# A change to a kernel

A Trainium2 kernel in raw Bass. Each change is traced through the code before it is run; then its result is given, and at the end why.

## The inputs

From the reference program:

~~~python
kernel_name = 'mk_flamingo_gated_d2_seqx_r8_a7bb2d'
~~~

The reference program's inputs, by name, type and shape:

~~~text
x: float32 [64, 64, 256]
ctx_2048: float32 [64, 64, 256]
g_xattn: float32 [2]
g_ffn: float32 [2]
L0_xattn_q_w: float32 [256, 2048]
L0_xattn_q_b: float32 [2048]
L0_xattn_k_w: float32 [256, 2048]
L0_xattn_k_b: float32 [2048]
L0_xattn_v_w: float32 [256, 2048]
L0_xattn_v_b: float32 [2048]
L0_xattn_ki_w: float32 [256, 2048]
L0_xattn_ki_b: float32 [2048]
L0_xattn_vi_w: float32 [256, 2048]
L0_xattn_vi_b: float32 [2048]
L0_xattn_o_w: float32 [2048, 256]
L0_xattn_o_b: float32 [256]
L0_xattn_nq_s: float32 [2048]
L0_xattn_nkt_s: float32 [2048]
L0_xattn_nki_s: float32 [2048]
L0_ffn_W: float32 [256, 256]
L0_ffn_b: float32 [256]
L0_ffn_lora_A: float32 [8, 16, 256]
L0_ffn_lora_B: float32 [8, 256, 16]
L0_ffn_gate_w: float32 [8, 256]
L0_ffn_gate_b: float32 [8]
L1_ffn_A: float32 [8, 64, 256]
L1_ffn_Bw: float32 [8, 256, 64]
L1_ffn_Wg: float32 [8, 256]
~~~

## The kernel

This version passes the check below. Parts that the changes do not touch are left out, as marked.

~~~python
from contextlib import ExitStack
import concourse.bass as bass
from concourse import mybir
F32 = mybir.dt.float32
F32R = mybir.dt.float32r
I32 = mybir.dt.int32
ALU = mybir.AluOpType
ACT = mybir.ActivationFunctionType
AXX = mybir.AxisListType.X
P = 128
BATCH, SEQ, D = 64, 64, 256
H, HD = 16, 128
INNER = H * HD
PAIRS = H // 2
DC = D // P
# ... lines 16 to 32 left out
        self.sem, self.per = sem, per
    def count(self, g, i):
        return g * self.per + (i + 1)
    def wait(self, eng, g, i):
        if not isinstance(g, int) or self.count(g, i) > 0:
            eng.wait_ge(self.sem, self.count(g, i))
class Chain:
    def __init__(self, eng, sem):
        self.eng, self.sem, self.base, self.n = eng, sem, 0, 0
    def start(self, base):
        self.base, self.n = base, 0
    def mark(self, ins):
        self.n += 1
        ins.then_inc(self.sem, 1)
    def wait(self):
        self.eng.wait_ge(self.sem, self.base + self.n)
    def link(self, ins):
        self.mark(ins)
        self.wait()
def rsqrt_guess(dve, chain, y, t, v):
    chain.link(dve.tensor_scalar(t.bitcast(I32), v.bitcast(I32), 1, None, ALU.logical_shift_right))
    chain.link(dve.tensor_scalar(y.bitcast(I32), t.bitcast(I32), -1.0, float(RSQRT_SEED), ALU.mult, ALU.add))
def rsqrt_newton(dve, chain, y, t, v, steps):
    for _ in range(steps):
        chain.link(dve.tensor_tensor(t, y, y, ALU.mult))
        chain.link(dve.scalar_tensor_tensor(out=t, in0=t, scalar=-0.5, in1=v, op0=ALU.mult, op1=ALU.mult))
        chain.link(dve.scalar_tensor_tensor(out=y, in0=t, scalar=1.5, in1=y, op0=ALU.add, op1=ALU.mult))
def moments(dve, chain, moment, var_eps, stats):
    for t in range(NT):
        chain.mark(dve.bn_aggr(moment[:, t, :], stats[:, t, :]))
    chain.wait()
    chain.link(dve.tensor_scalar(var_eps, moment[:, :, 1], LN_EPS, None, ALU.add))
def is_body(b, n):
    return isinstance(b, int) and b == n
def identity(pool, sem, ident):
    pool.memset(ident, 0.0).then_inc(sem, 1)
    pool.wait_ge(sem, 1)
    pool.affine_select(out=ident, in_=ident, compare_op=ALU.not_equal, fill=1.0, base=0,
                       pattern=[[-1, P]], channel_multiplier=1).then_inc(sem, 1)
IDENT_READY = 2
BSQ_READY = 2
PREP_USES = 2 + 2 * 10
# ... lines 75 to 81 stand in the diff
    return last
def layers(nc, stack, x, ctx, g_xattn, g_ffn, q_w, q_b, ki_w, ki_b, vi_w, vi_b, o_w, o_b, nq_s, nki_s,
           lora_w, b0, lora_a, lora_b, gate_w, gate_b, exp_a, exp_b, wg1, out, v_dram, o_dram, c_dram):
    x_t = x.rearrange("b s d -> (b s) d").rearrange("(g t p) d -> g p t d", g=NG, p=P)
    c_t = ctx.rearrange("b s d -> (b s) d").rearrange("(g t p) d -> g p t d", g=NG, p=P)
    c_pairs = ctx.rearrange("(g q t b) s d -> t q g b s d", g=NG, q=2, t=2)
    out_t = out.rearrange("b s d -> (b s) d").rearrange("(g t p) d -> g p t d", g=NG, p=P)
    def sb(name, shape, dt=F32):
        return stack.enter_context(nc.sbuf_tensor(name, shape, dt))
    def both(name, shape):
        return sb(name + "_hi", shape, F32R), sb(name + "_lo", shape, F32R)
    def sem(name):
        return stack.enter_context(nc.semaphore(name))
    def signal(name, per):
        return Signal(sem(name), per)
    ident = sb("ident", [P, P])
    ones = sb("ones", [P, P])
    tg = sb("tg", [P, 4])
    tgh = sb("tgh", [P, 1])
    obias = sb("obias", [P, D])
    bias0 = sb("bias0", [P, D])
    gbias = sb("gbias", [P, E0])
    prefer = sb("prefer", [P, NT, E0])
    vecs = sb("vecs", [P, 5 * H])
    qscale = sb("qscale", [P, H])
    qbias = sb("qbias", [P, H])
    bsq = sb("bsq", [P, 2, H])
    beta = sb("beta", [P, 2])
    gram = sb("gram", [P, 2, DC, D + 1])
    w_hi = {n: sb(f"{n}_hi", [P, DC, INNER], F32R) for n in "qk"}
    w_lo = {n: sb(f"{n}_lo", [P, DC, INNER], F32R) for n in "qk"}
    sv = sb("sv", [P, 2, 2, DC, 2 * HD], F32R)
    so = sb("so", [P, 2, 2, 2, D], F32R)
    xin = sb("xin", [P, NT, D])
    cin = sb("cin", [P, NT, D])
    xs = sb("xs", [P, DC, GT])
    cs = sb("cs", [P, DC, GT])
    xres = sb("xres", [P, NT, D])
    stats = sb("stats", [P, NT, 6])
# ... lines 121 to 132 left out
    with ExitStack() as early:
        raw = [early.enter_context(nc.sbuf_tensor(f"raw{i}", [P, INNER], F32)) for i in range(4)]
# ... lines 135 to 143 left out
    pt = sb("pt", [P, 2, 2, P])
# ... lines 145 to 148 left out
    with ExitStack() as early:
        wt = early.enter_context(nc.sbuf_tensor("wt", [P, H, D + 1], F32))
# ... lines 151 to 156 left out
    with ExitStack() as early:
        vraw = early.enter_context(nc.sbuf_tensor("vraw", [P, DC, INNER], F32))
# ... lines 159 to 173 left out
    ct = sb("ctf", [P, DC, GT])
    with ExitStack() as early:
        xa = early.enter_context(nc.sbuf_tensor("xa", [P, NT, C0 + E0], F32))
        xg = early.enter_context(nc.sbuf_tensor("xg", [P, NT, C0], F32))
        xgt = (early.enter_context(nc.sbuf_tensor("xgt_hi", [P, GT], F32R)),
               early.enter_context(nc.sbuf_tensor("xgt_lo", [P, GT], F32R)))
    with ExitStack() as early:
        hmt = (early.enter_context(nc.sbuf_tensor("hmt_hi", [P, 2, CT1, P], F32R)),
               early.enter_context(nc.sbuf_tensor("hmt_lo", [P, 2, CT1, P], F32R)))
    th = sb("th", [P, B_NT, DC, D])
    stats2 = sb("stats2", [P, NT, 6])
    moment2 = sb("moment2", [P, NT, 2])
    var_eps2 = sb("var_eps2", [P, NT])
    ntmp2 = sb("ntmp2", [P, NT])
    rstd2 = sb("rstd2", [P, NT])
    shift2 = sb("shift2", [P, NT])
    lg0 = sb("lg0", [P, NT, E0])
    work = sb("work", [P, NT, E0])
    pick = [sb(f"pick{i}", [P, NT, E0]) for i in range(2)]
    top = sb("top", [P, 2, NT])
    best = sb("best", [P, NT])
    gexp = sb("gexp", [P, NT])
    gw = sb("gw", [P, 2, NT])
    gates = sb("gates", [P, NT, E0])
    csum = sb("csum", [P, NT])
    lg1 = sb("lg1", [P, NT, E1])
    ex1 = sb("ex1", [P, NT, E1])
    coef = sb("coef", [P, NT, E1])
    gt = sb("gt", [E1, GT])
    banks = [stack.enter_context(nc.psum_tensor(f"bank{i}", [P, 512], F32)) for i in range(8)]
    o_ps, pj_ps, at_ps, pv_ps, side = banks[0:2], banks[2:4], banks[4], banks[5], banks[6:8]
    s_ident = sem("s_ident")
    s_ones = sem("s_ones")
    s_vec = sem("s_vec")
    s_gate = sem("s_gate")
    s_bias = sem("s_bias")
    s_obias = sem("s_obias")
    s_tanh = sem("s_tanh")
# ... lines 212 to 218 stand in the diff
    s_chain = sem("s_chain")
    s_vraw = sem("s_vraw")
    s_oraw = sem("s_oraw")
    s_vhi = sem("s_vhi")
    s_vlo = sem("s_vlo")
    s_ohi = sem("s_ohi")
    s_olo = sem("s_olo")
    s_vkept = [sem(f"s_vkept{i}") for i in range(2)]
    s_okept = [sem(f"s_okept{i}") for i in range(2)]
    s_late = sem("s_late")
    late_full = signal("late_full", 7)
    late_hi = signal("late_hi", 7)
    late_lo = signal("late_lo", 7)
    sv_in = [signal(f"sv_in{i}", 16 * PAIRS // 2) for i in range(2)]
    so_in = [signal(f"so_in{i}", 16 * PAIRS // 2) for i in range(2)]
    xin_in = signal("xin_in", 16)
    cin_in = signal("cin_in", 64)
    xres_in = signal("xres_in", 16)
    xres_ready = signal("xres_ready", 1)
    scales_ready = signal("scales_ready", 1)
    xn_ready = signal("xn_ready", 1)
    tr_full = signal("tr_full", NT)
    tr_read = signal("tr_read", NT)
    gr_full = signal("gr_full", NT)
    gr_read = signal("gr_read", 2 * NT)
    diag_ready = signal("diag_ready", 1)
    rk_full = signal("rk_full", 1)
    rr_ready = signal("rr_ready", 1)
    split_hi = signal("split_hi", 2)
    split_lo = signal("split_lo", 2)
    pj_full = signal("pj_full", 3 * H)
    pj_read = signal("pj_read", 3 * H)
    qk_full = signal("qk_full", H)
    l_ready = signal("l_ready", H)
    e_ready = signal("e_ready", H)
    p_ready = signal("p_ready", H)
    pt_full = signal("pt_full", H)
    pt_ready = [signal(f"pt_ready{i}", H) for i in range(2)]
# ... lines 257 to 327 left out
    for (name, i, _, read), bank in FIRST:
        HOME[name, i, 0] = banks[bank], newest[bank]
        newest[bank] = read, 0, i
    for b in range(NG):
        for name, i, part, read in SIDE:
            if part in parts_of(b):
                bank = 6 + count % 2
                HOME[name, i, b + GROUP[part]] = banks[bank], newest[bank]
# ... lines 336 to 348 left out
    for g, uses, where in END:
        for (name, i, _, read), bank in zip(uses, where):
            HOME[name, i, g] = banks[bank], newest[bank]
# ... lines 352 to 358 left out
    def turned_rows(g, t):
        if g >= NEXT:
            return [v["q"][:, 0, t * C1:(t + 1) * C1].rearrange("p (k n) -> p k n", k=CT1) for v in (w_hi, w_lo)]
# ... lines 362 to 407 left out
    def attention_parts(g, h):
        return [v["k"][:, 0, 0:GT] for v in (w_hi, w_lo)] if (g, h) == (LAST, H - 2) else [ao_hi, ao_lo]
# ... lines 410 to 415 left out
    def _(sp):
# ... lines 417 to 460 left out
            return c_dram[g] if isinstance(g, int) else c_dram[bass.ds(g, 1)].rearrange("g p n -> p (g n)")
        def keep_context(g):
            dst = turned_view(g)
            sp.wait_ge(tr_read.sem, tr_read.count(g, NT - 1))
            sp.dma_start(dst, cs[:, :, :].rearrange("p c n -> p (c n)")).then_inc(cs_kept.sem, 16)
        def load_context(g):
            if is_body(g, 0):
                sp.wait_ge(s_olo, PAIRS)
            else:
                sp.wait_ge(att_full.sem, att_full.count(g - 1, 1))
                sp.wait_ge(csum_ready.sem, csum_ready.count(g - 1, 0))
            sp.dma_start(cin2[:, :, :], view(c_t, g)).then_inc(cin2_in.sem, 16)
            src = turned_view(g)
            sp.wait_ge(cs_kept.sem, cs_kept.count(g, 15))
            sp.dma_start(ct[:, :, :].rearrange("p c n -> p (c n)"), src).then_inc(ctf_in.sem, 16)
        def load_residual(g):
            x2_ready.wait(sp, g - 1, 1)
            sp.dma_start(xres[:, :, :], view(x_t, g)).then_inc(xres_in.sem, 16)
        def store(g):
            sp.wait_ge(y_ready.sem, y_ready.count(g, 1))
            sp.dma_start(view(out_t, g), x2[:, :, :]).then_inc(out_sent.sem, 16)
        def store_half(g, j):
            sp.wait_ge(y_ready.sem, y_ready.count(g, j))
            sp.dma_start(out_t[g][:, 2 * j:2 * j + 2, :], tokens(g)[:, 2 * j:2 * j + 2, :]).then_inc(out_sent.sem, 16)
        def body(b):
            for h in range(1, H, 2):
                fetch_outputs(b, (h - 1) // 2)
                if h + 3 < H:
                    fetch_values(b, (h + 3) // 2, h)
                elif not is_body(b, NG - 1):
                    fetch_values(b, (h + 3 - H) // 2, h)
                if h == 7 and not is_body(b, 1):
                    store(b - 2)
                if h == 9 and not is_body(b, NG - 1):
                    keep_context(b + 1)
                if h == 11:
                    load_residual(b)
                if h == 13 and b + 2 < NG:
# ... lines 499 to 510 stand in the diff
        sp.dma_start(vraw[:, :, :], vi_w.rearrange("(c p) n -> p c n", p=P)).then_inc(s_vraw, 16)
        sp.dma_start(tg[:, 0:2], g_xattn.partition_broadcast(P)).then_inc(s_gate, 16)
        sp.dma_start(tg[:, 2:4], g_ffn.partition_broadcast(P)).then_inc(s_gate, 16)
        sp.dma_start(obias[:, :], o_b.partition_broadcast(P)).then_inc(s_bias, 16)
        sp.dma_start(bias0[:, :], b0.partition_broadcast(P)).then_inc(s_bias, 16)
        sp.dma_start(gbias[:, :], gate_b.partition_broadcast(P)).then_inc(s_bias, 16)
        load_residual(0)
        sp.dma_start(oraw[:, :, :], o_w.rearrange("(h p) d -> p h d", h=H)).then_inc(s_oraw, 16)
        keep_context(0)
        load_inputs(1)
        keep_values(0)
        keep_values(1)
        for h in range(H):
            if h % 2:
                keep_outputs((h - 1) // 2)
                if h == 9:
                    keep_context(1)
                if h == 13:
                    load_inputs(2)
            elif h:
                if h // 2 + 1 < PAIRS:
                    keep_values(h // 2 + 1)
                if h == H - 4:
                    load_late()
            if h >= H - 3 and h % 2:
                fetch_values(0, (h + 3 - H) // 2, h)
        load_context(0)
        body(1)
        for b in range(2, NG - 1):
            body(b)
        body(NG - 1)
        store(NEXT)
        store_half(LAST, 0)
        store_half(LAST, 1)
        out_sent.wait(sp, LAST, 31)
    @block.gpsimd
    def _(pool):
        identity(pool, s_ident, ident[:, :])
        pool.memset(ones[:, :], 1.0).then_inc(s_ones, 1)
# ... lines 550 to 560 stand in the diff
            for t in range(NT):
                last = pool.tensor_tensor(xres[:, t, :], xres[:, t, :], obias[:, :], ALU.add)
            last.then_inc(xres_ready.sem, 1)
        def with_mixture_bias(s):
            pool.wait_ge(xn1_ready.sem, xn1_ready.count(s, 0))
            if s == LAST:
                pool.wait_ge(xn_half[0], 1)
            for t in range(NT):
                last = pool.tensor_tensor(xres[:, t, :], xres[:, t, :], bias0[:, :], ALU.add)
            last.then_inc(x1b_ready.sem, 1)
        def with_context_sum(s):
            pool.wait_ge(xn2_ready.sem, xn2_ready.count(s, 0))
            if s == LAST:
                pool.wait_ge(xn_half[1], 1)
            pool.wait_ge(csum_ready.sem, csum_ready.count(s, 0))
            for t in range(NT):
                x = tokens(s)[:, t, :]
                last = pool.tensor_tensor(x, x, csum[:, t:t + 1].to_broadcast([P, D]), ALU.add)
            last.then_inc(x2c_ready.sem, 1)
        def body(b):
            with_mixture_bias(b - 1)
            with_context_sum(b - 1)
            if not is_body(b, NG):
                with_output_bias(b)
        with_output_bias(0)
        body(1)
        for b in range(2, NG - 1):
            body(b)
        body(NG - 1)
        body(NG)
    @block.scalar
    def _(act):
# ... lines 593 to 599 stand in the diff
            if p == 0:
                act.wait_ge(s_vraw, 16)
            if p >= 2:
                act.wait_ge(pj_full.sem, pj_full.count(0, 3 * (2 * p - 3) + 1))
                act.wait_ge(s_vkept[p % 2], 16 * (p // 2))
            act.activation(v_half(sv, p, 0), vraw[:, :, 2 * p * HD:2 * (p + 1) * HD], ACT.Copy).then_inc(s_vhi, 1)
        def output_high(p):
            if p == 0:
                act.wait_ge(s_oraw, 16)
            if p >= 2:
                act.wait_ge(o_full.sem, o_full.count(0, 2 * p - 3))
                act.wait_ge(s_okept[p % 2], 16 * (p // 2))
            act.activation(v_half(so, p, 0), oraw[:, 2 * p:2 * p + 2, :], ACT.Copy).then_inc(s_ohi, 1)
        def normalise(g):
            act.wait_ge(scales_ready.sem, scales_ready.count(g, 0))
            for t in range(NT):
                last = act.activation(xin[:, t, :], xin[:, t, :], ACT.Identity, scale=rstd[:, t:t + 1],
                                      bias=shift[:, t:t + 1])
            last.then_inc(xn_ready.sem, 1)
        def transposed(g, t):
            act.wait_ge(tr_full.sem, tr_full.count(g, t))
            if t == 0:
                cs_kept.wait(act, g - 1, 15)
            b = bank_of("tr", t, g)
            act.activation(xs[:, :, t * P:(t + 1) * P], b[:, 0:D].rearrange("p (c n) -> p c n", c=DC), ACT.Copy)
            act.activation(cs[:, :, t * P:(t + 1) * P],
                           b[:, D:2 * D].rearrange("p (c n) -> p c n", c=DC), ACT.Copy).then_inc(tr_read.sem, 1)
        def split_context(g):
            act.wait_ge(tr_read.sem, tr_read.count(g, NT - 1))
            pj_full.wait(act, g - 1, 3 * (H - 1) + 1)
            act.activation(ct_hi[:, :, :], cs[:, :, :], ACT.Copy).then_inc(split_hi.sem, 1)
        def split_tokens(g):
            pj_full.wait(act, g - 1, 3 * (H - 1) + 2)
            act.activation(xt_hi[:, :, :], xs[:, :, :], ACT.Copy).then_inc(split_hi.sem, 1)
        def attn_hi(g, h):
            act.wait_ge(pv_full.sem, pv_full.count(g, h))
            act.activation(attention_parts(g, h)[0][:, :], attention_bank(g, h)[:, :], ACT.Identity,
                           bias=vecs[:, 4 * H + h % H:4 * H + h % H + 1]).then_inc(ao_hi_ready.sem, 1)
        def exps(g, h):
# ... lines 639 to 646 left out
        def project(g, h, j):
# ... lines 648 to 652 left out
            elif j == 1:
# ... lines 654 to 748 left out
        def step(b, h):
            main = live(b, h)
            share(b, h, "a")
            if live(b, h - ATT_LAG):
                attn_hi(b, h - ATT_LAG)
# ... lines 754 to 759 left out
            if live(b, h - 1):
                exps(b, h - 1)
            if main:
                project(b, h, 1)
                if h == H - 1 and not is_body(b, NG - 1):
                    split_context(b + 1)
            share(b, h, "d")
            if main:
                project(b, h, 2)
                if h == H - 1 and not is_body(b, NG - 1):
                    split_tokens(b + 1)
            share(b, h, "e")
        def end():
            later_normalise(LAST, 0, xres, xn1_ready, (2, 3))
            for j in range(2):
                turned(LAST, "xt1", j, xt1_full, x2t[0], xt1_hi_ready)
            for t in range(NT):
                mixture_rows(LAST, t)
            for t in range(NT):
                expert_high(NEXT, t)
            gate_exp(LAST)
            gated_high(LAST)
            later_normalise(LAST, 1, tokens(LAST), xn2_ready, (2, 3))
            for j in range(B_NT):
                affinity(LAST, j)
            later_normalise(LAST, 2, tokens(LAST), xn3_ready, (2, 3))
            for j in range(2):
                turned(LAST, "xt3", j, xt3_full, x2t[0], xt3_hi_ready)
            turned_gates(LAST)
            expert_exp(LAST)
            for t in range(NT):
                expert_high(LAST, t)
        high_part(0)
        high_part(1)
        high_part(2)
        normalise(0)
        transposed(0, 0)
        transposed(0, 1)
# ... lines 798 to 811 stand in the diff
            step(0, h)
        for h in range(H):
            step(1, h)
        for b in range(2, NG - 1):
            for h in range(H):
                step(b, h)
        for h in range(H):
            step(LAST, h)
        exps(LAST, H - 1)
        attn_hi(LAST, H - 3)
        prob_copy(LAST, H - 2)
        expert_exp(NEXT)
        attn_hi(LAST, H - 2)
        prob_copy(LAST, H - 1)
        attn_hi(LAST, H - 1)
# ... lines 827 to 850 stand in the diff
                                     wt[:, h, c * P:D + 1], start=h == 0, stop=h == H - 1)
                if f == 3:
                    last.then_inc(s_prep, 1)
        def take(name, j, g):
            bank, before = HOME[name, j, g]
            if before is not None:
                read, group, i = before
                read.wait(pe, group, i)
            return bank
        def transposes(b, t):
            g, dst = b + 1, take("tr", t, b + 1)
            if t == 0:
                pe.wait_ge(xn_ready.sem, xn_ready.count(g, 0))
                pe.wait_ge(cin_in.sem, cin_in.count(g, 63))
                split_lo.wait(pe, g - 1, 1)
            for n, src in enumerate((xin, cin)):
                for c in range(DC):
                    last = pe.transpose(dst[:, (2 * n + c) * P:(2 * n + c + 1) * P], src[:, t, c * P:(c + 1) * P],
                                        ident[:, :])
            last.then_inc(tr_full.sem, 1)
        def gram_products(b, t):
            g = b + 1
            pe.wait_ge(tr_read.sem, tr_read.count(g, t))
            for n, src in enumerate((xs, cs)):
                dst = take("gr", 2 * t + n, g)
                for c in range(DC):
                    last = pe.matmul(dst[:, c * P:D + 1], src[:, c, t * P:(t + 1) * P],
                                     gram[:, n, c, c * P:D + 1], start=c == 0, stop=c == DC - 1)
            last.then_inc(gr_full.sem, 1)
        def norms(b):
            dst = take("rk", 0, b + 1)
            pe.wait_ge(diag_ready.sem, diag_ready.count(b + 1, 0))
            pe.matmul(dst[:, :], ones[:, :], diag[:, :, :].rearrange("p t n -> p (t n)"),
                      start=True, stop=True).then_inc(rk_full.sem, 1)
        def prob_transpose(g, h):
            pe.wait_ge(p_ready.sem, p_ready.count(g, h))
            if (g, h) == (LAST, H - 2):
                pj_read.wait(pe, g, 3 * H - 2)
# ... lines 889 to 891 left out
            for q in range(2):
                last = pe.transpose(bank[:, q * P:(q + 1) * P],
                                    prob[:, 2 * q:2 * q + 2, :].rearrange("p t l -> p (t l)"), ident[:, :])
# ... lines 895 to 946 left out
        def project(g, h, j):
# ... lines 948 to 952 left out
            for c in range(DC):
                last = three(pe, b[:, :], (w_hi[n][:, c, cols], w_lo[n][:, c, cols]), (hi[:, c, :], lo[:, c, :]),
                             start=c == 0, stop=c == DC - 1)
            last.then_inc(pj_full.sem, 1)
        def turned(s, name, j, src, full):
            dst = take(name, j, s)
            for t in range(2):
                for c in range(DC):
                    last = pe.transpose(dst[:, (t * DC + c) * P:(t * DC + c + 1) * P],
                                        src[:, 2 * j + t, c * P:(c + 1) * P], ident[:, :])
# ... lines 963 to 970 left out
        def gated_rows(s):
            dst = take("xg", 0, s)
            pe.wait_ge(xg_ready.sem, xg_ready.count(s, 0))
            for t in range(NT):
                last = pe.transpose(dst[:, t * P:(t + 1) * P], xg[:, t, :], ident[:, :])
# ... lines 976 to 989 left out
        def affinity(s, t):
# ... lines 991 to 993 left out
            elif s == LAST or t == 0:
# ... lines 995 to 1021 left out
        def gate_logits(s):
            dst = take("lg", 0, s)
            pe.wait_ge(gt_ready.sem, gt_ready.count(s, 0))
            for t in range(NT):
                last = pe.transpose(dst[:, t * E1:(t + 1) * E1], gt[:, t * P:(t + 1) * P], ident[0:E1, 0:E1])
# ... lines 1027 to 1033 left out
        def expert_turned(s, t):
            dst, rows = take("hm", t, s), chosen(s, t)
            pe.wait_ge(hm_ready.sem, hm_ready.count(s, t))
            for k in range(CT1):
                last = pe.transpose(dst[:, k * P:(k + 1) * P], rows[:, k * P:(k + 1) * P], ident[:, :])
# ... lines 1039 to 1048 left out
        def late_turned(u):
# ... lines 1050 to 1052 left out
            for src, rows, at in late_uses[u][0]:
                last = pe.transpose(dst[:, at:at + rows], src, ident[0:rows, 0:rows])
# ... lines 1055 to 1115 left out
        def step(b, h):
# ... lines 1117 to 1119 left out
            if live(b, h - ATT_LAG):
                attend(b, h - ATT_LAG)
# ... lines 1122 to 1162 left out
            for t in range(NT):
                last = mixture_lora(LAST, dst[t // 2], t)
                if t % 2:
                    last.then_inc(lora_full.sem, 1)
            awake(take("aff", 0, LAST), 4)
            pe.wait_ge(x2_ready.sem, x2_ready.count(LAST, 1))
            awake(take("aff", 0, LAST), 14)
            pe.wait_ge(scales[1].sem, scales[1].count(LAST, 0))
            awake(take("aff", 0, LAST), 3)
            for t in range(NT):
                affinity(LAST, t)
            for j in range(2):
                second_attention(LAST, j)
            for j in range(2):
                expert_out(NEXT, j)
            pe.wait_ge(scales[2].sem, scales[2].count(LAST, 0))
            awake(take("xt3", 0, LAST), 3)
            pe.wait_ge(xn_half[2], 1)
            turned(LAST, "xt3", 0, xn, xt3_full)
            pe.wait_ge(xn3_ready.sem, xn3_ready.count(LAST, 0))
            turned(LAST, "xt3", 1, xn, xt3_full)
            awake(take("gt", 0, LAST), 4)
            turned_gates(LAST)
            expert_rows(LAST, 0)
            gate_logits(LAST)
            expert_rows(LAST, 1)
            expert_rows(LAST, 2)
            expert_turned(LAST, 0)
            expert_rows(LAST, 3)
            expert_turned(LAST, 1)
            expert_out(LAST, 0, (0,))
            expert_turned(LAST, 2)
            expert_out(LAST, 0, (1,))
            expert_turned(LAST, 3)
            expert_out(LAST, 1)
        pe.wait_ge(s_ident, IDENT_READY)
        pe.wait_ge(s_vec, 80)
        pe.transpose(banks[TURN_BANKS][:, 0:5 * H], vrow[:, :], ident[0:5 * H, 0:5 * H]).then_inc(s_prep, 1)
        pe.wait_ge(s_ones, 1)
# ... lines 1202 to 1229 stand in the diff
        for t in range(NT):
            gram_products(-1, t)
        for h in range(H):
            if h == ATT_LAG:
                pe.wait_ge(s_ptzero, 1)
            step(0, h)
        for h in range(H):
            step(1, h)
        for b in range(2, NG - 1):
            for h in range(H):
                step(b, h)
        for h in range(H):
            step(LAST, h)
        scores(LAST, H - 1)
        gate_logits(NEXT)
        output(LAST, H - 4)
        attend(LAST, H - 3)
        prob_transpose(LAST, H - 2)
        attend(LAST, H - 2)
        prob_transpose(LAST, H - 1)
        output(LAST, H - 3)
        attend(LAST, H - 1)
        output(LAST, H - 2)
        output(LAST, H - 1)
        end()
    @block.vector
    def _(dve):
        chain = Chain(dve, s_chain)
        use = [0]
        def prepared(bank):
            use[0] += 1
            dve.wait_ge(s_prep, use[0])
            return banks[bank]
# ... lines 1263 to 1278 stand in the diff
                              v_half(sv, p, 0).bitcast(F32), ALU.subtract).then_inc(s_vlo, 1)
        def output_low(p):
            dve.wait_ge(s_ohi, p + 1)
            dve.tensor_tensor(v_half(so, p, 1), oraw[:, 2 * p:2 * p + 2, :], v_half(so, p, 0).bitcast(F32),
                              ALU.subtract).then_inc(s_olo, 1)
        def gram_copies(n):
            b = prepared(TURN_BANKS)
            dve.tensor_copy(gram[:, n, 0, 0:P], b[:, 0:P])
            dve.tensor_scalar(gram[:, n, 0, P:D + 1], b[:, P:D + 1], 2.0, None, ALU.mult).then_inc(s_prepev, 1)
            b = prepared(TURN_BANKS + 1)
            dve.tensor_copy(gram[:, n, 1, P:D], b[:, P:D])
            dve.tensor_scalar(gram[:, n, 1, D:D + 1], b[:, D:D + 1], 2.0, None, ALU.mult).then_inc(s_prepev, 1)
        def tile_stats(g):
            dve.wait_ge(xin_in.sem, xin_in.count(g, 15))
            for t in range(NT):
                chain.mark(dve.bn_stats(stats[:, t, :], xin[:, t, :]))
        def tile_variances():
            chain.wait()
            moments(dve, chain, moment, var_eps[:, :], stats)
            rsqrt_guess(dve, chain, rstd[:, :], nt_t[:, :], var_eps[:, :])
        def tile_scales():
            rsqrt_newton(dve, chain, rstd[:, :], nt_t[:, :], var_eps[:, :], 3)
            dve.scalar_tensor_tensor(out=shift[:, :], in0=moment[:, :, 0], scalar=-1.0, in1=rstd[:, :],
                                     op0=ALU.mult, op1=ALU.mult).then_inc(scales_ready.sem, 1)
        def gram_sums(g, t):
            dve.wait_ge(gr_full.sem, gr_full.count(g, t))
            if t > 0:
                dve.wait_ge(gr_read.sem, gr_read.count(g, 2 * t - 1))
            for n, src in enumerate((xin, cin)):
                b = bank_of("gr", 2 * t + n, g)
                dve.tensor_tensor_reduce(gram_j[:, n, :], b[:, 0:D], src[:, t, :], 1.0, b[:, D:D + 1], ALU.mult,
                                         ALU.add, sums[:, n * NT + t:n * NT + t + 1]).then_inc(gr_read.sem, 1)
        def square_norms(g):
            dve.wait_ge(gr_read.sem, gr_read.count(g, 2 * NT - 1))
            for n in range(2):
                half = slice(n * NT, (n + 1) * NT)
                chain.mark(dve.tensor_scalar(sums_b[:, half], sums[:, half], beta[:, n:n + 1],
                                             1.0 / INNER, ALU.add, ALU.mult))
# ... lines 1317 to 1320 left out
        def norm_factors():
            rsqrt_newton(dve, chain, rqk[:, :], nqk_t[:, :], sums_b[:, :], 2)
            for t in range(NT):
                last = dve.tensor_scalar(diag[:, t, :], ident[:, :], rqk[:, NT + t:NT + t + 1], None, ALU.mult)
# ... lines 1325 to 1334 left out
        def split(g, n):
            lo, hi, src = ((ct_lo, ct_hi, cs), (xt_lo, xt_hi, xs))[n]
            dve.wait_ge(split_hi.sem, split_hi.count(g, n))
            dve.tensor_tensor(lo[:, :, :], src[:, :, :], hi[:, :, :].bitcast(F32),
                              ALU.subtract).then_inc(split_lo.sem, 1)
# ... lines 1340 to 1342 left out
        def attn_lo(g, h):
# ... lines 1344 to 1346 left out
            dve.scalar_tensor_tensor(out=lo[:, :], in0=attention_bank(g, h)[:, :], scalar=vecs[:, v:v + 1],
                                     in1=hi[:, :].bitcast(F32), op0=ALU.add,
                                     op1=ALU.subtract).then_inc(ao_ready.sem, 1)
# ... lines 1350 to 1381 left out
        def turned_low(s, name, j, hi_ready, ready):
            dve.wait_ge(hi_ready.sem, hi_ready.count(s, j))
            hi, lo = [feature_major(v, j) for v in x2t]
            dve.tensor_tensor(lo, token_major(bank_of(name, j, s)), hi.bitcast(F32), ALU.subtract).then_inc(ready.sem, 1)
# ... lines 1386 to 1401 left out
        def mixture_choice(s):
# ... lines 1403 to 1407 left out
            dve.tensor_tensor(best[:, :], top[:, 1, :], top[:, 0, :], ALU.subtract).then_inc(gap_ready.sem, 1)
# ... lines 1409 to 1421 left out
        def gated_low(s):
            dve.wait_ge(xgt_hi_ready.sem, xgt_hi_ready.count(s, 0))
            dve.tensor_tensor(xgt[1][:, :], bank_of("xg", 0, s)[:, :], xgt[0][:, :].bitcast(F32),
                              ALU.subtract).then_inc(xgt_ready.sem, 1)
# ... lines 1426 to 1438 left out
        def expert_choice(s):
            dve.wait_ge(lg1_read.sem, lg1_read.count(s, 0))
            first_of_largest(coef[:, :, :], top[:, 0, :], pick[0][:, :, :])
            dve.tensor_tensor(lg1[:, :, :], coef[:, :, :], wide(top[:, 0, :]), ALU.subtract).then_inc(lg1_ready.sem, 1)
# ... lines 1443 to 1453 left out
        def expert_low(s, t):
            dve.wait_ge(hmt_hi_ready.sem, hmt_hi_ready.count(s, t))
            hi, lo = [v.rearrange("p k n -> p (k n)") for v in turned_rows(s, t)]
            dve.tensor_tensor(lo, bank_of("hm", t, s)[:, :], hi.bitcast(F32), ALU.subtract).then_inc(hmt_ready.sem, 1)
        def late_low(u):
            dve.wait_ge(late_hi.sem, late_hi.count(0, u))
            for at, n, dst in late_uses[u][1]:
                end = dve.tensor_tensor(dst[1], bank_of("late", u, 0)[:, at:at + n], dst[0].bitcast(F32), ALU.subtract)
# ... lines 1462 to 1573 left out
        def step(b, h):
# ... lines 1575 to 1581 left out
            if live(b, h - ATT_LAG):
                attn_lo(b, h - ATT_LAG)
# ... lines 1584 to 1610 left out
            mixture_choice(LAST)
            mixture_weights(LAST)
            gated_low(LAST)
            dve.wait_ge(x1b_ready.sem, x1b_ready.count(LAST, 0))
            for j in range(2):
                residual(LAST, "lora", j, lora_full, tg[:, 2:3], xres, x2_ready)
            dve.wait_ge(x2_ready.sem, x2_ready.count(LAST, 1))
            scales_at_once(LAST, 1, x)
            for t in range(NT):
                expert_low(NEXT, t)
            dve.wait_ge(x2c_ready.sem, x2c_ready.count(LAST, 0))
            for j in range(2):
                residual(LAST, "att", j, att_full, tgh[:, 0:1], x, x3_ready)
            dve.wait_ge(x3_ready.sem, x3_ready.count(LAST, 1))
            scales_at_once(LAST, 2, x)
            for j in range(2):
                residual(NEXT, "y", j, y_full, tg[:, 3:4], x2, y_ready)
            for j in range(2):
                turned_low(LAST, "xt3", j, xt3_hi_ready, xt3_ready)
            expert_logits(LAST)
            expert_choice(LAST)
            expert_scale(LAST)
            chosen_expert(LAST, 0)
            chosen_expert(LAST, 1)
            expert_low(LAST, 0)
            chosen_expert(LAST, 2)
            expert_low(LAST, 1)
            chosen_expert(LAST, 3)
            expert_low(LAST, 2)
            residual(LAST, "y", 0, y_full, tg[:, 3:4], x, y_ready)
            expert_low(LAST, 3)
            residual(LAST, "y", 1, y_full, tg[:, 3:4], x, y_ready)
        dve.tensor_copy(vecs[:, :], prepared(TURN_BANKS)[:, 0:5 * H]).then_inc(s_prepev, 1)
        dve.wait_ge(s_prepev, 1)
        chain.mark(dve.tensor_tensor(bsq[:, 0, :], vecs[:, 0:H], vecs[:, 0:H], ALU.mult))
        chain.mark(dve.tensor_tensor(bsq[:, 1, :], vecs[:, 3 * H:4 * H], vecs[:, 3 * H:4 * H], ALU.mult))
        assert chain.n == BSQ_READY
        chain.link(dve.tensor_tensor(qscale[:, :], vecs[:, H:2 * H], vecs[:, 2 * H:3 * H], ALU.mult))
        chain.mark(dve.tensor_tensor(qbias[:, :], vecs[:, 0:H], qscale[:, :], ALU.mult))
# ... lines 1650 to 1671 stand in the diff
        value_low(0)
        gram_sums(0, 2)
        gram_sums(0, 3)
        square_norms(0)
        norm_factors()
        value_low(1)
        dve.wait_ge(s_tanh, 1)
        dve.wait_ge(s_bias, 48)
        dve.tensor_scalar(obias[:, :], obias[:, :], tg[:, 0:1], None, ALU.mult).then_inc(s_obias, 1)
        chain.mark(dve.tensor_scalar(bias0[:, :], bias0[:, :], tg[:, 2:3], None, ALU.mult))
        chain.link(dve.tensor_scalar(tgh[:, :], tg[:, 1:2], 0.5, None, ALU.mult))
        for h in range(H):
            if h == ATT_LAG:
                dve.wait_ge(s_ptzero, 1)
            step(0, h)
        for b in range(1, NG):
            for h in range(H):
                step(b, h)
        probabilities(LAST, H - 2)
        logits(LAST, H - 1)
        expert_logits(NEXT)
        expert_choice(NEXT)
        prob_copy(LAST, H - 2)
        attn_lo(LAST, H - 3)
        probabilities(LAST, H - 1)
        attn_lo(LAST, H - 2)
        prob_copy(LAST, H - 1)
        expert_scale(NEXT)
        attn_lo(LAST, H - 1)
        end()
_INS = ["x", "ctx_2048", "g_xattn", "g_ffn", "L0_xattn_q_w", "L0_xattn_q_b", "L0_xattn_ki_w", "L0_xattn_ki_b",
        "L0_xattn_vi_w", "L0_xattn_vi_b", "L0_xattn_o_w", "L0_xattn_o_b", "L0_xattn_nq_s", "L0_xattn_nki_s",
        "L0_ffn_W", "L0_ffn_b", "L0_ffn_lora_A", "L0_ffn_lora_B", "L0_ffn_gate_w", "L0_ffn_gate_b",
        "L1_ffn_A", "L1_ffn_Bw", "L1_ffn_Wg"]
def build(nc, a, out):
    v_dram = nc.dram_tensor("v_scratch", (PAIRS, P, 2 * DC * 2 * HD), F32, kind="Internal").ap()
    o_dram = nc.dram_tensor("o_scratch", (PAIRS, P, 2 * 2 * D), F32, kind="Internal").ap()
    c_dram = nc.dram_tensor("c_scratch", (NG, P, DC * GT), F32, kind="Internal").ap()
    with ExitStack() as stack:
        layers(nc, stack, a["x"], a["ctx_2048"], a["g_xattn"], a["g_ffn"],
               *(a["L0_xattn_" + n] for n in ("q_w", "q_b", "ki_w", "ki_b", "vi_w", "vi_b", "o_w", "o_b",
                                              "nq_s", "nki_s")),
               *(a["L0_ffn_" + n] for n in ("W", "b", "lora_A", "lora_B", "gate_w", "gate_b")),
               *(a["L1_ffn_" + n] for n in ("A", "Bw", "Wg")), out, v_dram, o_dram, c_dram)
def kernel(**inputs):
    import numpy as _np
    import concourse.bacc as _bacc
    from concourse import mybir as _mybir
    from concourse.bass_utils import run_bass_kernel_spmd as _run
    nc = _bacc.Bacc("TRN2", target_bir_lowering=False, num_devices=1, dynamic_dma_scratch_size=DMA_SCRATCH)
    arrays, args = {}, {}
    for name in _INS:
        a = _np.ascontiguousarray(inputs[name])
        arrays[f"in_{name}_dram"] = a
        args[name] = nc.dram_tensor(f"in_{name}_dram", a.shape, _mybir.dt.from_np(a.dtype), kind="ExternalInput").ap()
    out = nc.dram_tensor("out_dram", (BATCH, SEQ, D), F32, kind="ExternalOutput").ap()
    build(nc, args, out)
    return _run(nc, [arrays], core_ids=[0]).results[0]["out_dram"]
~~~

## The check

Each version is built for the chip and then run in the instruction-level simulator with its race detector on. The run must end, and the outputs must be finite and agree with the reference within bounds. A version can fail by a data race, a semaphore race, a deadlock, NaN or inf, wrong values, a read of memory that it has not written, or a refusal by the build. The simulator fills memory that was never written with NaN and refuses most reads of bytes that still belong to an earlier tile.

## Change 1, to the kernel above

~~~diff
--- before.py
+++ after.py
@@ -75,7 +75,7 @@
 TURN_BANKS = 4
 TURN_LAG, ATT_LAG, OUT_LAG = 2, 3, 4
 POINTS = "abcde"
-DVE_LOWS, POOL_LOWS = (0, 3), (1, 2)
+LOWS = 4
 def three(pe, out, lhs, rhs, start, stop, **kw):
     for n, (a, b) in enumerate(((0, 0), (0, 1), (1, 0))):
         last = pe.matmul(out, lhs[a], rhs[b], start=start and n == 0, stop=stop and n == 2, **kw)
@@ -212,7 +212,7 @@
     s_raw = [sem(f"s_raw{i}") for i in range(4)]
     s_first = sem("s_first")
     s_whi = sem("s_whi")
-    s_wlo = {"dve": sem("s_wlo_dve"), "pool": sem("s_wlo_pool")}
+    s_wlo = sem("s_wlo")
     s_prep = sem("s_prep")
     s_prepev = sem("s_prepev")
     s_ptzero = sem("s_ptzero")
@@ -499,12 +499,11 @@
                     load_inputs(b + 2)
                 if h == 15:
                     load_context(b)
-        for c in range(DC):
-            sp.dma_start(raw[c][:, 0:INNER // 4], q_w[c * P:(c + 1) * P, 0:INNER // 4]).then_inc(s_first, 16)
+        sp.dma_start(raw[0][:, 0:INNER // 2], q_w[0:P, 0:INNER // 2]).then_inc(s_first, 16)
         for j, v in enumerate((q_b, nq_s, nki_s, ki_b, vi_b)):
             sp.dma_start(vrow[j * H:(j + 1) * H, :], v.rearrange("(h d) -> h d", h=H)).then_inc(s_vec, 16)
-        for c in range(DC):
-            sp.dma_start(raw[c][:, INNER // 4:], q_w[c * P:(c + 1) * P, INNER // 4:]).then_inc(s_raw[c], 16)
+        sp.dma_start(raw[0][:, INNER // 2:], q_w[0:P, INNER // 2:]).then_inc(s_raw[0], 16)
+        sp.dma_start(raw[1][:, :], q_w[P:2 * P, :]).then_inc(s_raw[1], 16)
         load_inputs(0)
         for c in range(DC):
             sp.dma_start(raw[2 + c][:, :], ki_w[c * P:(c + 1) * P, :]).then_inc(s_raw[2 + c], 16)
@@ -550,11 +549,6 @@
         for e in range(E0):
             pool.memset(prefer[:, :, e:e + 1], float(E0 - e)).then_inc(s_ones, 1)
         pool.memset(pt[:, :, :], 0.0).then_inc(s_ptzero, 1)
-        for i in POOL_LOWS:
-            n, c = "qk"[i // 2], i % 2
-            pool.wait_ge(s_whi, i + 1)
-            pool.tensor_tensor(w_lo[n][:, c, :], raw[i][:, :], w_hi[n][:, c, :].bitcast(F32),
-                               ALU.subtract).then_inc(s_wlo["pool"], 1)
         pool.wait_ge(s_obias, 1)
         def with_output_bias(b):
             pool.wait_ge(xres_in.sem, xres_in.count(b, 15))
@@ -593,7 +587,7 @@
         def high_part(i):
             n, c = "qk"[i // 2], i % 2
             if i == 0:
-                act.wait_ge(s_first, 32)
+                act.wait_ge(s_first, 16)
             act.wait_ge(s_raw[i], 16)
             act.activation(w_hi[n][:, c, :], raw[i][:, :], ACT.Copy).then_inc(s_whi, 1)
         def value_high(p):
@@ -798,14 +792,12 @@
         high_part(3)
         transposed(0, 2)
         transposed(0, 3)
-        act.wait_ge(s_wlo["pool"], 1)
+        act.wait_ge(s_wlo, 2)
         split_context(0)
-        act.wait_ge(s_wlo["dve"], 1)
         split_tokens(0)
         value_high(0)
         value_high(1)
-        act.wait_ge(s_wlo["dve"], len(DVE_LOWS))
-        act.wait_ge(s_wlo["pool"], len(POOL_LOWS))
+        act.wait_ge(s_wlo, LOWS)
         act.wait_ge(s_gate, 32)
         act.activation(tg[:, :], tg[:, :], ACT.Tanh).then_inc(s_tanh, 1)
         for h in range(H):
@@ -827,24 +819,23 @@
         end()
     @block.tensor
     def _(pe):
-        def turn_weight(n, f):
-            for c in range(DC):
-                i, j = 2 * n + c, 2 * f + c
-                if f == 0 and n == 0:
-                    pe.wait_ge(s_first, 32)
-                elif f <= 1:
-                    pe.wait_ge(s_raw[i], 16)
-                if j >= TURN_BANKS:
-                    pe.wait_ge(s_prepev, 2 + 10 * n + j - TURN_BANKS + 1)
-                elif n == 1:
-                    pe.wait_ge(s_prepev, 2 + j + TURN_BANKS + 1)
-                b = banks[j % TURN_BANKS]
-                for k in range(4):
-                    h = 4 * f + k
-                    last = pe.transpose(b[:, k * P:(k + 1) * P], raw[i][:, h * P:(h + 1) * P], ident[:, :])
-                last.then_inc(s_prep, 1)
+        def turn_weight(n, c, f):
+            i, j = 2 * n + c, TURN_BANKS * c + f
+            if f == 0 and i > 0:
+                pe.wait_ge(s_raw[i], 16)
+            if i == 0 and f == 0:
+                pe.wait_ge(s_first, 16)
+            if i == 0 and f == 2:
+                pe.wait_ge(s_raw[0], 16)
+            if i > 0:
+                pe.wait_ge(s_prepev, 2 + 10 * n + j - TURN_BANKS + 1 if c else 2 + TURN_BANKS + f + 1)
+            b = banks[f]
+            for k in range(4):
+                h = 4 * f + k
+                last = pe.transpose(b[:, k * P:(k + 1) * P], raw[i][:, h * P:(h + 1) * P], ident[:, :])
+            last.then_inc(s_prep, 1)
         def gram_matrix(n, f):
-            pe.wait_ge(s_prepev, 2 + 10 * n + 2 * f + 2)
+            pe.wait_ge(s_prepev, 2 + 10 * n + TURN_BANKS + f + 1)
             for c in range(DC):
                 for h in range(4 * f, 4 * f + 4):
                     last = pe.matmul(banks[TURN_BANKS + c][:, c * P:D + 1], wt[:, h, c * P:(c + 1) * P],
@@ -1202,28 +1193,25 @@
         pe.wait_ge(s_chain, BSQ_READY)
         pe.matmul(banks[TURN_BANKS + 1][:, 0:2 * H], ones[:, :], bsq[:, :, :].rearrange("p n h -> p (n h)"),
                   start=True, stop=True).then_inc(s_prep, 1)
-        turn_weight(0, 0)
-        turn_weight(0, 1)
-        gram_matrix(0, 0)
-        turn_weight(0, 2)
-        gram_matrix(0, 1)
-        turn_weight(0, 3)
-        gram_matrix(0, 2)
-        gram_matrix(0, 3)
+        for f in range(4):
+            turn_weight(0, 0, f)
+        turn_weight(0, 1, 0)
+        for f in range(4):
+            if f < 3:
+                turn_weight(0, 1, f + 1)
+            gram_matrix(0, f)
         transposes(-1, 0)
         transposes(-1, 1)
-        turn_weight(1, 0)
-        turn_weight(1, 1)
+        for f in range(4):
+            turn_weight(1, 0, f)
         transposes(-1, 2)
         transposes(-1, 3)
-        gram_matrix(1, 0)
-        turn_weight(1, 2)
-        gram_matrix(1, 1)
-        turn_weight(1, 3)
-        gram_matrix(1, 2)
-        gram_matrix(1, 3)
-        pe.wait_ge(s_wlo["dve"], len(DVE_LOWS))
-        pe.wait_ge(s_wlo["pool"], len(POOL_LOWS))
+        turn_weight(1, 1, 0)
+        for f in range(4):
+            if f < 3:
+                turn_weight(1, 1, f + 1)
+            gram_matrix(1, f)
+        pe.wait_ge(s_wlo, LOWS)
         pe.wait_ge(s_prepev, PREP_USES - 2)
         project(0, 0, 0)
         pe.wait_ge(s_prepev, PREP_USES)
@@ -1263,16 +1251,14 @@
         def bias_column(n):
             v = (0, 3)[n] * H
             dve.tensor_copy(wt[:, :, D:D + 1], vecs[:, v:v + H].unsqueeze(2))
-        def weight_copies(f):
-            for c in range(DC):
-                b = prepared((2 * f + c) % TURN_BANKS)
-                dve.tensor_copy(wt[:, 4 * f:4 * f + 4, c * P:(c + 1) * P],
-                                b[:, :].rearrange("p (h n) -> p h n", h=4)).then_inc(s_prepev, 1)
+        def weight_copy(c, f):
+            dve.tensor_copy(wt[:, 4 * f:4 * f + 4, c * P:(c + 1) * P],
+                            prepared(f)[:, :].rearrange("p (h n) -> p h n", h=4)).then_inc(s_prepev, 1)
         def low_part(i):
             n, c = "qk"[i // 2], i % 2
             dve.wait_ge(s_whi, i + 1)
             dve.tensor_tensor(w_lo[n][:, c, :], raw[i][:, :], w_hi[n][:, c, :].bitcast(F32),
-                              ALU.subtract).then_inc(s_wlo["dve"], 1)
+                              ALU.subtract).then_inc(s_wlo, 1)
         def value_low(p):
             dve.wait_ge(s_vhi, p + 1)
             dve.tensor_tensor(v_half(sv, p, 1), vraw[:, :, 2 * p * HD:2 * (p + 1) * HD],
@@ -1650,22 +1636,29 @@
         dve.tensor_reduce(beta[:, :], prepared(TURN_BANKS + 1)[:, 0:2 * H].rearrange("p (n h) -> p n h", n=2), AXX,
                           ALU.add).then_inc(s_prepev, 1)
         bias_column(0)
-        for f in range(3):
-            weight_copies(f)
+        for f in range(4):
+            weight_copy(0, f)
+        weight_copy(1, 0)
+        weight_copy(1, 1)
         tile_stats(0)
-        weight_copies(3)
+        weight_copy(1, 2)
         tile_variances()
         tile_scales()
+        weight_copy(1, 3)
         low_part(0)
+        low_part(1)
         gram_copies(0)
         bias_column(1)
-        weight_copies(0)
-        weight_copies(1)
+        for f in range(4):
+            weight_copy(0, f)
+        weight_copy(1, 0)
+        weight_copy(1, 1)
+        low_part(2)
+        weight_copy(1, 2)
         low_part(3)
-        weight_copies(2)
+        weight_copy(1, 3)
         split(0, 0)
         split(0, 1)
-        weight_copies(3)
         gram_copies(1)
         gram_sums(0, 0)
         gram_sums(0, 1)
~~~

### Trace

1. The hunks in order.
- `DVE_LOWS, POOL_LOWS` become `LOWS = 4`.
- The `s_wlo` pair becomes one semaphore.
- SP: the first q load is now one DMA of `raw[0][:, 0:1024]` on `s_first`. The rest of `raw[0]` goes on `s_raw[0]`, and all of `raw[1]` on `s_raw[1]`.
- Pool: the low-part loop for i = 1, 2 is removed.
- ACT: `s_first` is awaited at 16. `s_wlo` is awaited at 2 before both splits and at `LOWS` before the tanh.
- PE: `turn_weight(n, c, f)` handles one bank per call, with new `s_prepev` targets. `gram_matrix` gets a new target. The call order changes and one `s_wlo` wait remains.
- DVE: `weight_copy(c, f)`, `low_part` on the single semaphore, and a new call order.

2. Do the load waits cover each turned column? A call turns columns 512f to 512f+511. For i=0, f=0 and 1 read columns 0..1023 after `pe.wait_ge(s_first, 16)`, whose only DMA adds 16. f=2 and 3 read 1024..2047 after `s_raw[0]` at 16. For i=1, 2, 3 the f=0 call waits for `s_raw[i]` at 16, each with one full-row DMA. ACT's `high_part(0)` waits for both `s_first` and `s_raw[0]`. The Trainium skill's DMA page says that the full 16 means all data has landed, and each awaited value is the full total of its semaphore. Closed by those waits.

3. Does the `s_prep` numbering match the banks DVE reads? PE: the vector transpose is 1 (bank 4) and the ones product 2 (bank 5). `turn_weight(0,0,0..3)` gives 3..6 in banks 0..3. `turn_weight(0,1,0..3)` gives 7..10 in banks 0..3. `gram_matrix(0,3)` gives 11, 12 in banks 4, 5. For n=1: 13..16, 17..20, 21, 22. The total is `PREP_USES = 22`. DVE calls `prepared` for vecs 1, beta 2, `weight_copy(0,0..3)` 3..6, `weight_copy(1,0..3)` 7..10, `gram_copies(0)` 11, 12, then 13..16, 17..20, 21, 22. Each `prepared(f)` names the bank that its number filled.

4. Is a bank rewritten before its copy has read it? `s_prepev` follows the same numbers. For i=1, j = 4+f, so the wait is 2+0+j-4+1 = 3+f, which is the copy of (0,f). For i=2, c is 0, so the wait is 7+f, the copy of n=0's (1,f); f=3 gives 10. For i=3 the wait is 2+10+f+1 = 13+f, the copy of n=1's (0,f). For i=0 the banks are fresh. Every reuse of banks 0..3 is behind the right read.

5. Does the gram product see complete `wt` rows? `gram_matrix(n,f)` waits for 2+10n+4+f+1: 7..10 for n=0 and 17..20 for n=1. That is the c=1 copy of f. The c=0 copy of the same f and `bias_column` precede it on the Vector queue, which is strict FIFO by the skill's TensorE page. Bank 4/5 reuse: `gram_matrix(0,0)` needs 7, beyond the vecs and beta reads at 1 and 2. `gram_matrix(1,0)` needs 17, beyond `gram_copies(0)` at 11 and 12.

6. Can DVE overwrite `wt` while PE still reads it for n=0? `bias_column(1)` and the second `weight_copy(0,0)` follow `gram_copies(0)`, which waits for `s_prep` 11 and 12, the last gram products. Those finish after all earlier matmuls. No overlap remains.

7. Is there a cycle between PE and DVE? For n=0, DVE copies 3..8, then waits for `xin`, whose loads depend on no copy. PE: `turn(0,1,1)` needs 4, `gram(0,0)` needs 7, `turn(0,1,2)` needs 5 and gives 9, `gram(0,1)` needs 8, `turn(0,1,3)` needs 6 and gives 10, `gram(0,2)` needs 9, `gram(0,3)` needs 10. DVE gives 9, then `tile_scales`, then 10, all satisfiable. `low_part(0)` and `low_part(1)` need `s_whi` 1 and 2, which ACT gives before `normalise(0)`.

8. What of the n=1 part, where ACT takes part? PE `transposes(-1,0)` needs `xn_ready`, which needs `scales_ready` (given) and three high parts (DMAs only). `turn_weight(1,0,f)` needs 7..10 (given). `transposes(-1,2)` may need ACT's first `tr_read`, which ACT gives after `tr_full`. DVE's `low_part(2)` needs `s_whi` 3. `low_part(3)` needs 4, given after `transposed(0,1)`, which needs only transposes already issued. `turn(1,1,2)` needs 15, `gram(1,0)` 17, `gram(1,1)` 18, `turn(1,1,3)` 16, `gram(1,2)` 19, `gram(1,3)` 20. None waits for a split. ACT's `s_wlo` 2 comes from low parts 0 and 1, issued by DVE before any n=1 copy. The suspicion of deadlock does not hold.

9. Which buffers reuse `raw`? The allocations after `early` are left out. The old ACT waits, pool 1 (i=1) before `split_context` and DVE 1 (i=0) before `split_tokens`, concern `raw[1]` and `raw[0]`. The new `s_wlo` at 2 means low parts 0 and 1 are both done, as DVE is the sole incrementer and works in order. PE's reads of both are done as well: ACT has waited for `tr_full`, issued after every n=0 turn. DVE's `split` now follows `weight_copy(1,3)`, so PE has also finished turning `raw[3]`; nothing became looser there.

10. Do the moved Vector instructions disturb the chain? `tile_stats` marks four; the inserted `weight_copy(1,2)` marks nothing; `tile_variances` begins with `chain.wait()`. The scales now run before `weight_copy(1,3)`; they write `moment`, `rstd` and `shift`. Both orders ran them while `raw[0]` was still awaited by `low_part(0)`, and nothing printed ties them to the turned bytes.

11. What did the removed Pool block carry? Its `s_whi` waits and two low parts. Pool next waits for `s_obias` and `xres_in`, which guard what it touches, `xres` and `obias`. DVE now writes all four `w_lo` blocks after `dve.wait_ge(s_whi, i + 1)`. The operands are fp32 in SBUF, legal as in the old parts 0 and 3.

12. Who reads `w_lo`, and are banks 0..3 free for projections? PE waits for `s_wlo` at 4, all its increments, then `s_prepev` 20, the last weight copy, before `project(0,0,0)`, and 22 before the gram products. The `tr` bank map is left out; the turns between `transposes(-1,1)` and `transposes(-1,2)` occupied all of banks 0..3 before as well as now.

13. Weighing: no fault was found. The riskiest new access is the turning of `raw[2]` into banks 0..3 directly after the n=0 copies; `2 + TURN_BANKS + f + 1` closes it. A residual doubt is the unseen aliasing of `raw` and `wt`. The forecast is that the version passes.

Verdict before the run: it passes the check (chance of passing: 90 in 100).

### Result

The version failed with a data race.

~~~text
RaceCondition: Single-core race (core 0)
WRITE(pt) without proper synchronization with prior op WRITE(pt) which is Pool instruction #17, but this WRITE is only synchronized with Pool instructions through #8.
Prior Instruction I-505 :  PL Memset out=[dt.float32@pt_set:[[512, 128], [1, 512]]] mode=Const constant=0  update:S[s_ptzero]++1
Current Instruction I-14276 : DVE TensorCopy wait:S[pt_full]>=1 out=[dt.float32@pt_set+32832:[[512, 64], [128, 4], [1, 64]]] in=[dt.float32@bank5_set+32768:[[512, 64], [1, 256]]]  update:S[pt_ready1]++1
~~~

## Trying a fix

The message says that DVE's TensorCopy into pt, I-14276, knows Pool only through #8, while the memset of pt is Pool #17. That copy waits for pt_full at 1, so it is the first prob_copy. DVE's own `s_ptzero` wait stands at `h == ATT_LAG`, step 3; the copy likely runs at step 2. Before the change, PE waited for both Pool low parts, queued behind the memset, and pt_full passed that order on. Deleting Pool's low parts and the `s_wlo["pool"]` waits removed it. ACT also calls prob_copy, lost the same waits and has no printed `s_ptzero` wait. Each writer needs `s_ptzero` before its first copy; waiting before both step loops needs no guess about left-out steps. PE's wait already precedes its first attend.

~~~diff
--- before.py
+++ after.py
@@ -799,4 +799,5 @@
         value_high(1)
         act.wait_ge(s_wlo, LOWS)
+        act.wait_ge(s_ptzero, 1)
         act.wait_ge(s_gate, 32)
         act.activation(tg[:, :], tg[:, :], ACT.Tanh).then_inc(s_tanh, 1)
@@ -1674,7 +1675,6 @@
         chain.mark(dve.tensor_scalar(bias0[:, :], bias0[:, :], tg[:, 2:3], None, ALU.mult))
         chain.link(dve.tensor_scalar(tgh[:, :], tg[:, 1:2], 0.5, None, ALU.mult))
+        dve.wait_ge(s_ptzero, 1)
         for h in range(H):
-            if h == ATT_LAG:
-                dve.wait_ge(s_ptzero, 1)
             step(0, h)
         for b in range(1, NG):
~~~

Both writers of pt now wait for the memset before any step. The memset precedes Pool's `s_obias` wait and depends on neither ACT nor DVE, so no cycle arises. Its single increment makes 1 the full count. The same wait orders DVE after the earlier prefer memsets on Pool. The remaining risk is another buffer, reused in left-out lines, that relied on the removed Pool order or on the old turn order; that seems less likely than a pass. Chance of passing: 88 in 100.

The patched version passed the check.

The run confirms that the reported pair on `pt` is ordered again; the patched version was not run on a chip. The patch cures that fault and keeps the change. DVE's wait now precedes every step; `h == TURN_LAG` would likely serve too. The try says that each writer needs its own `s_ptzero` wait, which is stricter than the rule: ACT's new wait precedes the tanh that raises `s_tanh`, and DVE waits for `s_tanh` before its steps, so ACT's wait also orders DVE after the memset. Neither wait was run alone, so the need for both is unproven. That ACT writes `pt`, and the step at which each copy runs, rest on left-out lines.

## Why change 1 failed

The deciding rule is from the Trainium skill's overview: engines synchronise only through semaphores. Before the change, PE's `pe.wait_ge(s_wlo["pool"], len(POOL_LOWS))` before `project(0, 0, 0)` gave that order, and everything after it inherited the memset. ACT's wait for the same count before the tanh gave it to DVE as well, through `dve.wait_ge(s_tanh, 1)`. On a chip a late memset would zero probabilities, but it is issued very early, so whether a run would be harmed is unclear.

The trace in hindsight. Step 11 went wrong. It asked "What did the removed Pool block carry?" and answered only with Pool's own waits and operands. It assumed that the increments of `s_wlo["pool"]` told others only about `w_lo`.

Step 12 repeated this by counting `s_wlo` to 4 without noting that no Pool increment is left in it. Step 9's comparison of the old and new ACT waits looked at `raw` alone.

No step visited `s_ptzero`, whose DVE wait is printed beside `ATT_LAG`. `TURN_LAG, ATT_LAG, OUT_LAG = 2, 3, 4` and the tail's `prob_copy(LAST, H - 2)` and `prob_copy(LAST, H - 1)`, left for after the loop, point to copies that lag by 2, so that this wait is likely one step late.

The `s_prep` numbering in step 3 and the bank reuse in step 4 hold.

To carry over. When a change moves work off an engine and drops its semaphore, list every earlier write of that engine which the dropped waits also ordered, and check that each is still ordered before every later access of the same bytes, by a wait of its own or by another chain of waits, counting the pipeline lag.
